# A change to a kernel

A Trainium2 kernel in Tile. Each change is traced through the code before it is run; then its result is given, and at the end why.

## The inputs

From the reference program:

~~~python
kernel_name = 'mk_gnn_preln_d1_gnn_r8_1a2732'
def setup_inputs(seed: int=0):
    np.random.seed(seed)
    _w = jnp.asarray
    def _rec_inputs():
        import jax
        import jax.numpy as jnp
        _gk = jax.random.key(seed)
        x = -0.0001394 + 0.9999 * jax.random.normal(jax.random.fold_in(_gk, 1), (6250, 768), jnp.float32)
        src = jax.random.randint(jax.random.fold_in(_gk, 2), (100000,), 0, 6250, jnp.int32)
        dst = jax.random.randint(jax.random.fold_in(_gk, 3), (100000,), 0, 6250, jnp.int32)
        _o = jnp.argsort(dst, stable=True)
        src = src[_o]
        dst = dst[_o]
        return (x, src, dst)
    x, src, dst = _rec_inputs()
    def _L0_gnn_setup():
        import jax, jax.numpy as jnp
        import numpy as np
        N = 6250
        E = 200000
        IN_DIM = 768
        HID = 256
        OUT_DIM = 768
        HEADS = 4
        NEG_SLOPE = 0.2
        def gat_conv(x, src, dst, W, a_src, a_dst, bias, heads):
            n = x.shape[0]
            h = (x @ W).reshape(n, heads, -1)
            alpha_s = (h * a_src[None]).sum(-1)
            alpha_d = (h * a_dst[None]).sum(-1)
            e = jax.nn.leaky_relu(alpha_s[src] + alpha_d[dst], NEG_SLOPE)
            m = jax.ops.segment_max(e, dst, num_segments=n)
            e = jnp.exp(e - m[dst])
            denom = jax.ops.segment_sum(e, dst, num_segments=n)
            alpha = e / (denom[dst] + 1e-16)
            out = jax.ops.segment_sum(h[src] * alpha[:, :, None], dst, num_segments=n)
            return out.reshape(n, -1) + bias
        key = jax.random.key(seed)
        ks = jax.random.split(key, 12)
        C1 = HID // HEADS
        x = jax.random.normal(ks[0], (N, IN_DIM), dtype=jnp.float32)
        edge_index = jax.random.randint(ks[1], (2, E), 0, N, dtype=jnp.int64)
        sc = lambda f: 1.0 / np.sqrt(f)
        W1 = jax.random.normal(ks[2], (IN_DIM, HEADS * C1), jnp.float32) * sc(IN_DIM)
        a_src1 = jax.random.normal(ks[3], (HEADS, C1), jnp.float32) * sc(C1)
        a_dst1 = jax.random.normal(ks[4], (HEADS, C1), jnp.float32) * sc(C1)
        b1 = jnp.zeros((HEADS * C1,), jnp.float32)
        W2 = jax.random.normal(ks[5], (HID, HID), jnp.float32) * sc(HID)
        a_src2 = jax.random.normal(ks[6], (1, HID), jnp.float32) * sc(HID)
        a_dst2 = jax.random.normal(ks[7], (1, HID), jnp.float32) * sc(HID)
        b2 = jnp.zeros((HID,), jnp.float32)
        Wm1 = jax.random.normal(ks[8], (HID, HID), jnp.float32) * sc(HID)
        bm1 = jnp.zeros((HID,), jnp.float32)
        Wm2 = jax.random.normal(ks[9], (HID, OUT_DIM), jnp.float32) * sc(HID)
        bm2 = jnp.zeros((OUT_DIM,), jnp.float32)
        return {'x': x, 'edge_index': edge_index, 'W1': W1, 'a_src1': a_src1, 'a_dst1': a_dst1, 'b1': b1, 'W2': W2, 'a_src2': a_src2, 'a_dst2': a_dst2, 'b2': b2, 'Wm1': Wm1, 'bm1': bm1, 'Wm2': Wm2, 'bm2': bm2}
    _L0_gnn_all = _L0_gnn_setup()
    _L0_gnn_in = {k: v for k, v in _L0_gnn_all.items() if k in ('W1', 'a_src1', 'a_dst1', 'b1', 'W2', 'a_src2', 'a_dst2', 'b2', 'Wm1', 'bm1', 'Wm2', 'bm2')}
    del _L0_gnn_all
    return {'x': x, 'src': src, 'dst': dst, 'L0_gnn_W1': _L0_gnn_in['W1'], 'L0_gnn_a_src1': _L0_gnn_in['a_src1'], 'L0_gnn_a_dst1': _L0_gnn_in['a_dst1'], 'L0_gnn_b1': _L0_gnn_in['b1'], 'L0_gnn_W2': _L0_gnn_in['W2'], 'L0_gnn_a_src2': _L0_gnn_in['a_src2'], 'L0_gnn_a_dst2': _L0_gnn_in['a_dst2'], 'L0_gnn_b2': _L0_gnn_in['b2'], 'L0_gnn_Wm1': _L0_gnn_in['Wm1'], 'L0_gnn_bm1': _L0_gnn_in['bm1'], 'L0_gnn_Wm2': _L0_gnn_in['Wm2'], 'L0_gnn_bm2': _L0_gnn_in['bm2']}
~~~

## The kernel

This version passes the check below. Parts that the changes do not touch are left out, as marked.

~~~python
from contextlib import ExitStack
from types import SimpleNamespace
import concourse.bass as bass
import concourse.tile as tile
from concourse import mybir
from concourse.bass import ds
from concourse.masks import make_identity
from concourse._compat import with_exitstack
F32 = mybir.dt.float32
BF16 = mybir.dt.bfloat16
I32 = mybir.dt.int32
U8 = mybir.dt.uint8
AF = mybir.ActivationFunctionType
ALU = mybir.AluOpType
AX = mybir.AxisListType
P = 128
N = 6250
E = 100000
IN_DIM = 768
HID = 256
OUT_DIM = 768
SLOPE = 0.2
EPS = 1e-5
BIG = 1e30
NT = -(-N // P)
NQ = 4 * NT
TPG = 4
NG = NQ
LEAD = 2 * P
EP = NG * TPG * P
NET = NG * TPG
FIRST = LEAD // P
LAST = -(-(LEAD + E) // P)
NU = NG // 2
AHEAD = 8
BY_ROWS = {"sync": (5, 32)}
SLACK = 7
PAD_DST = 1 << 20
LIMIT = 20.0
TPC = 8
CH = P * TPC
NCH = EP // CH
PAIR = 2 * P
SINGLE = {}
for name_, (rows_, _) in BY_ROWS.items():
    steps_ = -(-PAIR // rows_)
    SINGLE[name_] = range(steps_ + SLACK, NET // 2, steps_)
SINGLES = [k for r in SINGLE.values() for k in r]
# ... lines 49 to 71 left out
):
    nc = tc.nc
    KI = IN_DIM // P
    KH = HID // P
    def pool(name, bufs, **kw):
        return ctx.enter_context(tc.tile_pool(name=name, bufs=bufs, **kw))
# ... lines 78 to 80 left out
    ps = edges_stack.enter_context(tc.tile_pool(name="ps", bufs=2, space=bass.MemoryType.PSUM))
    def bcast(src, n, off=0):
        return bass.AP(tensor=src.tensor, offset=src.offset + off, ap=[[0, P], [1, n]])
    ident = const.tile([P, P], F32, name="ident")
    make_identity(nc, ident)
    iota = const.tile([P, P], F32, name="iota")
    nc.gpsimd.iota(iota, pattern=[[1, P]], base=0, channel_multiplier=0,
                   allow_small_or_imprecise_dtypes=True)
    pidx = const.tile([P, 1], F32, name="pidx")
    nc.gpsimd.iota(pidx, pattern=[[0, 1]], base=0, channel_multiplier=1,
                   allow_small_or_imprecise_dtypes=True)
    wbase = const.tile([P, NG, TPG], F32, name="wbase")
    nc.gpsimd.iota(wbase, pattern=[[32, NG], [0, TPG]], base=-64, channel_multiplier=0,
                   allow_small_or_imprecise_dtypes=True)
    iota_ps = ps.tile([P, P], F32, name="iota_ps", bufs=1)
    nc.vector.tensor_copy(iota_ps, iota)
    eps_c = const.tile([P, 1], F32, name="eps_c")
    nc.vector.memset(eps_c, EPS)
    idle = const.tile([P, 4 * P], BF16, name="idle")
    nc.vector.memset(idle, 0.0)
    ones_c = const.tile([P, 1], F32, name="ones_c")
    nc.vector.memset(ones_c, 1.0)
    keep = const.tile([P, 4], F32, name="keep")
# ... lines 104 to 106 left out
    src_i = const.tile([P, NET], I32, name="src_i")
    dst_f = const.tile([P, NET], F32, name="dst_f")
    dcol = const.tile([P, NET], F32, name="dcol")
    place_d = {layer: dram.tile([len(SINGLES), PAIR], I32, name=f"place_d{layer}") for layer in (1, 2)}
    dmod_d = dram.tile([NCH, CH], BF16, name="dmod_d")
    flags = const.tile([P, 4], F32, name="flags")
    heads = {1: 4, 2: 1}
    RW = {1: 4 * (HID // 4 + 1), 2: HID + 2}
    TW = {1: RW[1] + 4, 2: RW[2]}
    table, sd = {}, {}
    for layer, H in heads.items():
        table[layer] = dram.tile([NT * P, TW[layer]], F32, name=f"table{layer}")
        sd[layer] = const.tile([P, NT, 2 * H], F32, name=f"sd{layer}")
    def with_scores(ps, wp, W, WT, A, K, H, name):
        loaded = weights_in(wp, WT, A, K, H, name)
        w = wp.tile([P, K, HID + 2 * H], F32, name=name)
        nc.sync.dma_start(w[:, :, :HID], W.rearrange("(k p) f -> p k f", p=P))
        scores_in(ps, w, *loaded, K, H)
        return w
    def weights_in(wp, WT, A, K, H, name):
        a = wp.tile([P, KH, 2 * H], F32, name=f"{name}a")
        nc.scalar.dma_start(a, A.rearrange("(j p) h -> p j h", p=P))
        wt = wp.tile([P, KH, K * P], F32, name=f"{name}T")
        nc.sync.dma_start(wt, WT.rearrange("(j p) f -> p j f", p=P))
        return wt, a
    def scores_in(ps, w, wt, a, K, H):
        nc.vector.tensor_copy(w[:, :, HID:], scores(ps, wt, a, K, H))
    def scores(ps, wt, a, K, H):
        p = ps.tile([P, K, 2 * H], F32, name="aps", tag="e")
        for k in range(K):
            for j in range(KH):
                nc.tensor.matmul(p[:, k], wt[:, j, k * P:(k + 1) * P], a[:, j],
                                 start=(j == 0), stop=(j == KH - 1))
        return p
    def in_parts(eng, parts, f, a, b):
        eng.tensor_copy(parts[0], f)
        eng.tensor_sub(a, f, parts[0])
        eng.tensor_copy(parts[1], a)
        eng.tensor_sub(b, a, parts[1])
        eng.tensor_copy(parts[2], b)
    def runs(n):
        return [(a, b) for a, b in ((0, n // 16 * 16), (n // 16 * 16, n)) if a < b]
    def load_x(xp, i):
        n = min(P, N - i * P)
        t = xp.tile([P, IN_DIM], F32, name="xt", tag="xt")
        if n < P:
            nc.vector.memset(t, 0.0)
        for a, b in runs(n):
            nc.sync.dma_start(t[a:b], x[i * P + a:i * P + b])
        return t, n
    def heads_row(row):
        return row[:, :RW[1]].rearrange("p (h c) -> p h c", h=4)
    def edge_places(ones):
        dst_i = ones.tile([P, NET], I32, name="dst_i")
        dri = ones.tile([NCH, CH], I32, name="dri")
        for to, of in ((dst_i, dst_cols), (dri, dst_rows), (src_i, src_cols)):
# ... lines 163 to 165 left out
        for layer in bT:
# ... lines 167 to 169 left out
        b = ones.tile([P, OUT_DIM // P], F32, name="b")
# ... lines 171 to 173 left out
        drm = ones.tile([NCH, CH], BF16, name="drm")
# ... lines 175 to 183 left out
        some = ones.tile([n, PAIR], I32, name="some")
        at = 0
# ... lines 186 to 190 left out
        for layer in (1, 2):
# ... lines 192 to 195 left out
        bp = ones.tile([P, 3, OUT_DIM // P], BF16, name="bp")
        rest = ones.tile([P, 2, OUT_DIM // P], F32, name="brest")
# ... lines 198 to 201 left out
    bT = {layer: const.tile([P, KH], F32, name=f"bT{layer}") for layer in (1, 2)}
    gp = edges_stack.enter_context(tc.tile_pool(name="gathered", bufs=AHEAD + 2))
    rowsp = edges_stack.enter_context(tc.tile_pool(name="rows", bufs=3))
    maskp = edges_stack.enter_context(tc.tile_pool(name="masks", bufs=6))
    keptp = edges_stack.enter_context(tc.tile_pool(name="kept", bufs=1))
    kept = [keptp.tile([P, TW[1]], F32, name=f"kept{t}") for t in range(NT)]
    bm2_d = dram.tile([3, OUT_DIM], BF16, name="bm2_d")
    mask_d = dram.tile([NU * P, 8 * P], BF16, name="mask_d")
    edges_stack.enter_context(tc.manual_schedule())
    with tc.tile_pool(name="w1p", bufs=1) as wp, tc.tile_pool(name="x1", bufs=6) as xp, \
            tc.tile_pool(name="wk1", bufs=3) as wk, tc.tile_pool(name="once", bufs=1) as ones:
        xs, xTs, means, cents, rs = {}, {}, {}, {}, {}
        def fetch_x(i):
            xs[i], _ = load_x(xp, i)
        def fetch_xT(i):
            xTs[i] = xp.tile([P, KI, P], F32, name="xTt")
            nc.sync.dma_start(xTs[i], xT[i].rearrange("p (k n) -> p k n", k=KI))
        def moments(i):
            xt = xs.pop(i)
            stats = wk.tile([P, 2, nc.vector.BN_STATS_DIM], F32, name="stats")
            for j in range(2):
                nc.vector.bn_stats(stats[:, j], xt[:, j * 384:(j + 1) * 384])
            mv = wk.tile([P, 2], F32, name="mv")
            nc.vector.bn_aggr(mv, stats)
            std = wk.tile([P, 1], F32, name="std")
            nc.scalar.activation(std, mv[:, 1:2], AF.Sqrt, bias=eps_c)
            rstd = wk.tile([P, 1], F32, name="rstd", bufs=4)
            means[i] = mv, std, rstd
        def spread_means(i):
            mv, std, rstd = means[i]
            nc.vector.reciprocal(rstd, std)
            m_ps = ps.tile([P, P], F32, name="mean_ps", tag="n")
            nc.tensor.transpose(m_ps, mv[:, 0:1].to_broadcast([P, P]), ident)
            means[i] = m_ps, rstd
        def centre(i):
            m_ps, rstd = means.pop(i)
            c = wk.tile([P, KI, P], F32, name="cent", bufs=2)
            nc.vector.tensor_sub(c, xTs.pop(i), m_ps.unsqueeze(1).to_broadcast([P, KI, P]))
            r = wk.tile([P, KI, P], F32, name="r", bufs=2)
            nc.scalar.activation(r, c, AF.Relu)
            rs[i] = r, rstd
        def features1(i):
            r, rstd = rs.pop(i)
            h_ps = ps.tile([P, HID], F32, name="h_ps", tag="o", bufs=3)
            for k in range(KI):
                if (i, k) == (1, 2):
                    spread_means(2)
                nc.tensor.matmul(h_ps, r[:, k], w1[:, k], start=(k == 0), stop=(k == KI - 1))
            return h_ps, rstd
        def keep1(i, h_ps, rstd):
# ... lines 252 to 254 left out
            ha = wk.tile([P, 8, HID // 4], F32, name="ha", bufs=2)
# ... lines 256 to 259 left out
            else:
                nc.gpsimd.tensor_tensor(four, of, a1b, ALU.mult)
                for n in (HID // 8, HID // 16):
                    hb = wk.tile([P, 8, n], F32, name=f"ha{n}", bufs=2 if n > 16 else 4)
# ... lines 264 to 266 left out
        def scores1(i):
            nc.vector.tensor_reduce(sd[1][:, i], halves.pop(i), AX.X, ALU.add)
            nc.scalar.activation(kept[i][:, RW[1]:], sd[1][:, i, :4], AF.Copy)
        def store1(i):
            nc.sync.dma_start(table[1][i * P:(i + 1) * P], kept[i])
# ... lines 272 to 274 left out
        warm_ps = ps.tile([P, 4 * P], F32, name="warm_ps", tag="o", bufs=3)
        def warm(n):
            for _ in range(n):
                nc.tensor.matmul(warm_ps, idle[:, :P], idle, start=True, stop=True)
# ... lines 279 to 282 left out
        w1 = wp.tile([P, KI, HID], F32, name="w1")
# ... lines 284 to 288 left out
        a1b = wp.tile([P, 2, 4, HID // 4], F32, name="a1b")
# ... lines 290 to 334 left out
    def prepare(wk, layer, H):
        s, d = sd[layer][:, :, :H], sd[layer][:, :, H:]
        rho = wk.tile([P, NT, H], F32, name="rho")
        nc.scalar.activation(rho, d, AF.Exp, scale=SLOPE - 1.0)
        parts = wk.tile([P, NT, H, 3], BF16, name="parts")
        nc.vector.tensor_copy(parts[:, :, :, 0], rho)
        r1 = wk.tile([P, NT, H], F32, name="r1")
        nc.vector.tensor_sub(r1, rho, parts[:, :, :, 0])
        nc.vector.tensor_copy(parts[:, :, :, 1], r1)
        r2 = wk.tile([P, NT, H], F32, name="r2")
        nc.vector.tensor_sub(r2, r1, parts[:, :, :, 1])
        nc.vector.tensor_copy(parts[:, :, :, 2], r2)
        win = wk.tile([P, NG + 4, 3 * H], BF16, name="win")
        pv = parts.rearrange("p n h k -> p n (h k)").unsqueeze(2)
        for q in range(4):
            r = slice(32 * q, 32 * q + 32)
            to = win[r, q:q + NG].rearrange("p (n j) k -> p n j k", j=4)
            of = pv[r].to_broadcast([32, NT, 4, 3 * H])
            if q % 2:
                nc.scalar.activation(to, of, AF.Copy)
            else:
                nc.vector.tensor_copy(to, of)
        nc.vector.memset(win[64:96, 0:2], 0.0)
        nc.vector.memset(win[96:128, 0:3], 0.0)
        nc.vector.memset(win[0:32, NG:NG + 4], 0.0)
        e1 = wk.tile([P, NT, H], F32, name="e1")
        nc.scalar.activation(e1, s, AF.Exp)
        e2 = wk.tile([P, NT, H], F32, name="e2")
        nc.scalar.activation(e2, s, AF.Exp, scale=SLOPE)
        v = wk.tile([P, NT, H], F32, name="v")
        nc.vector.tensor_mul(v, e2, rho)
        own = wk.tile([P, NT, H], F32, name="own")
        nc.vector.tensor_max(own, v, e1)
        nc.vector.tensor_reduce(flags[:, layer - 1:layer], sd[layer].rearrange("p n k -> p (n k)"),
                                AX.X, ALU.max, apply_absolute_value=True)
        return SimpleNamespace(win=win, own=own)
    drow, mask = {}, {}
    def fetch_rows(r):
        if r < NET // 16:
            drow[r] = rowsp.tile([P, 16 * P], BF16, name="drow")
            nc.sync.dma_start(drow[r], bcast(dmod_d, 16 * P, r * 16 * P))
    def fetch_mask(u):
        if u < NU:
            mask[u] = maskp.tile([P, 8 * P], BF16, name="mask")
            nc.sync.dma_start(mask[u], mask_d[u * P:(u + 1) * P])
    def layer_edges(layer, H, node, pre, matched):
        C = HID // H
        with tc.tile_pool(name=f"eg{layer}", bufs=4) as eg, \
                tc.tile_pool(name=f"hw{layer}", bufs=8) as hwp, \
                tc.tile_pool(name=f"sum{layer}", bufs=4) as sums, \
                tc.tile_pool(name=f"sm{layer}", bufs=4) as sm:
            G, hot, e_ps, o_ps, single = {}, {}, {}, {}, {}
            def tiles(g):
                return range(max(TPG * g, FIRST) - TPG * g, min(TPG * g + TPG, LAST) - TPG * g)
            def gather(g):
                if not 0 <= g < NG:
                    return
                G[g] = gp.tile([P, TPG, max(TW.values())], F32, name="G")[:, :, :TW[layer]]
                for t in tiles(g):
                    k = TPG * g + t
                    if k // 2 in SINGLES:
                        continue
                    nc.gpsimd.indirect_dma_start(
                        out=G[g][:, t], out_offset=None, in_=table[layer],
                        in_offset=bass.IndirectOffsetOnAxis(ap=src_i[:, k:k + 1], axis=0))
            def fetch_singles(name):
                eng = getattr(nc, name)
                step, regs = BY_ROWS[name]
                W = 4 * TW[layer]
                of = table[layer].bitcast(U8).rearrange("n w -> (n w)").unsqueeze(0)
                def fetch_places(k):
                    t = eg.tile([1, PAIR], I32, name=f"place_{name}", bufs=2)
                    j = SINGLES.index(k)
                    nc.sync.dma_start(t, place_d[layer][j:j + 1])
                    return t
                places = [fetch_places(k) for k in SINGLE[name][:1]]
                for k, after in zip(SINGLE[name], [*SINGLE[name][1:], None]):
                    if after is not None:
                        places.append(fetch_places(after))
                    place = places.pop(0)
                    single[k] = eg.tile([P, 2, TW[layer]], F32, name=f"single_{name}", bufs=2)
# ... lines 416 to 427 left out
            def both(u):
                return tiles(2 * u)[0], TPG + tiles(2 * u + 1)[-1] + 1
            def make_mask(u):
                if not 0 <= u < NU:
                    return
                if layer == 2:
                    return fetch_mask(u + 1)
                a, b = (t * P for t in both(u))
                mask[u] = maskp.tile([P, 8 * P], BF16, name="mask")
                if u == 0:
                    nc.vector.memset(mask[u][:, :a], 0.0)
                at = u % 2 * 8 * P
                nc.vector.tensor_scalar(mask[u][:, a:b], drow[u // 2][:, at + a:at + b], pidx, None,
                                        ALU.is_equal)
                nc.sync.dma_start(mask_d[u * P:(u + 1) * P], mask[u])
            def make_hot(g):
                if layer == 2 or not 0 <= g < NG:
                    return
                T = tiles(g)
                k, n = TPG * g + T[0], len(T)
                hot[g] = eg.tile([P, TPG, P], F32, name="hot")
                nc.vector.tensor_tensor(
                    hot[g][:, T[0]:T[0] + n], iota_ps.unsqueeze(1).to_broadcast([P, n, P]),
                    dcol[:, k:k + n].unsqueeze(2).to_broadcast([P, n, P]), ALU.is_equal)
            def ranges(t):
                for u in (2 * t, 2 * t + 1):
                    a, b = both(u)
                    yield u, u % 2 * 8, a, b
            def meet(t):
                if t >= NT:
                    return
                e_ps[t] = ps.tile([P, 16, 6 * H], F32, name="e_ps", tag="e")
                for u, at, a, b in ranges(t):
                    m = mask.pop(u)
                    for k in range(a, b):
                        nc.tensor.matmul(e_ps[t][:, at + k, :3 * H], m[:, k * P:(k + 1) * P],
                                         pre.win[:, 2 * u + k // TPG + 1], start=True, stop=True)
            def join(t):
                if t >= NT:
                    return
                (_, _, a, _), (_, at, _, b) = ranges(t)
                T = slice(a, at + b)
                nc.vector.tensor_reduce(
                    e_ps[t][:, T, 3 * H:4 * H],
                    e_ps[t][:, T, :3 * H].rearrange("p t (h k) -> p t h k", k=3), AX.X, ALU.add)
            def pair(g, p):
                if 2 * p not in tiles(g):
                    return
                T = slice(2 * p, 2 * p + 2)
                Gp = single.pop(TPG // 2 * g + p, None)
                if Gp is None:
                    Gp = G[g][:, T]
                sc = Gp[:, :, RW[1]:] if layer == 1 else Gp[:, :, HID:HID + 1]
                e1 = sm.tile([P, 2, H], F32, name="e1")
                nc.scalar.activation(e1, sc, AF.Exp)
                e2 = sm.tile([P, 2, H], F32, name="e2")
                nc.scalar.activation(e2, sc, AF.Exp, scale=SLOPE)
                at = TPG * (g % 4) + 2 * p
                rho, v, w = (e_ps[g // 4][:, at:at + 2, k * H:(k + 1) * H] for k in range(3, 6))
                nc.vector.tensor_mul(v, e2, rho)
                if layer == 2:
                    w = sm.tile([P, 2, H], F32, name="w")
                    nc.vector.tensor_max(w, v, e1)
                    hw = hwp.tile([P, 2, P], F32, name="hw")
                    for t in range(2):
                        k = TPG * g + 2 * p + t
                        nc.vector.tensor_scalar(hw[:, t], iota_ps, dcol[:, k:k + 1], w[:, t],
                                                ALU.is_equal, ALU.mult)
                else:
                    nc.vector.tensor_max(w, v, e1)
                    hw = hwp.tile([P, 2, H, C + 1], F32, name="hw")
                    nc.vector.tensor_mul(
                        hw, Gp[:, :, :RW[1]].rearrange("p t (h c) -> p t h c", h=H),
                        w.unsqueeze(3).to_broadcast([P, 2, H, C + 1]))
                if g not in o_ps:
                    o_ps[g] = ps.tile([P, RW[layer]], F32, name="o_ps", tag="o", bufs=3)
                for t in range(2):
                    k = 2 * p + t
                    if layer == 2:
                        l, r = hw[:, t], Gp[:, t]
                    else:
                        l, r = hot[g][:, k], hw[:, t].rearrange("p h c -> p (h c)")
                    nc.tensor.matmul(o_ps[g], l, r[:, :RW[layer]], start=(k == tiles(g)[0]),
                                     stop=(k == TPG - 1))
            done, run, late = {}, {}, []
            def gather_up(g):
                if not 0 <= g < NG:
                    return
                acc = sums.tile([P, RW[layer]], F32, name="acc")
                last = g == NG - 1
                if g == 0:
                    nc.vector.tensor_copy(acc, o_ps.pop(g))
                else:
                    k = (g + 1) % 4
                    nc.vector.scalar_tensor_tensor(acc, run[0], ones_c if last else keep[:, k:k + 1],
                                                   o_ps.pop(g), ALU.mult, ALU.add)
                run[0] = acc
                t, q = divmod(g - 2, 4)
                if last:
                    late.append(node.steps(t, acc))
                elif 0 <= t < NT - 1:
                    if q == 0:
                        done[t] = sums.tile([P, RW[layer]], F32, name="sum", bufs=3)
                    r = slice(32 * q, 32 * q + 32)
                    nc.scalar.activation(done[t][r], acc[r], AF.Copy)
                    if q == 3:
                        late.append(node.steps(t, done.pop(t)))
            def advance(g):
                for _ in range(1 if g < NG - 4 else 2):
                    for step in list(late):
                        if next(step, 0) == 0:
                            late.remove(step)
            if layer == 1:
                for r in range(4):
# ... lines 542 to 550 left out
            for g in range(NG):
                t, j = divmod(g, 4)
                gather(g + AHEAD)
                pair(g, 0)
                advance(g)
                for f in by_rows:
                    next(f, None)
                make_hot(g + 1)
                if j == 0:
# ... lines 560 to 562 left out
                    meet(t + 1)
                elif j == 2:
                    node.ahead(t)
                else:
                    make_mask((g + 7) // 2)
                pair(g, 1)
                advance(g)
                for f in by_rows:
                    next(f, None)
                if j == 3:
                    join(t + 1)
                if g < NG - 3:
                    gather_up(g - 2)
                else:
                    if g == NG - 3:
                        gather_up(g - 2)
                    gather_up(g - 1)
                G.pop(g)
                hot.pop(g, None)
                if layer == 1 and g == NG - 3:
                    for k in range(5):
                        fetch_mask(k)
            gather_up(NG - 1)
            while late:
                advance(NG)
    def turn(o, p):
        for j in range(KH):
            nc.tensor.transpose(p[:, j], o[:, j * P:(j + 1) * P], ident)
    def straighten(wk, layer, p):
        rT = wk.tile([P, KH, P], F32, name="rT")
        for j in range(KH):
            nc.scalar.activation(rT[:, j], p[:, j], AF.Relu, bias=bT[layer][:, j:j + 1])
        return rT
    with tc.tile_pool(name="w2p", bufs=1) as wp, tc.tile_pool(name="wk2", bufs=2) as wk:
        w2 = []
        class Node1:
            mine = {}
            def prefetch(self, t):
                pass
            def ahead(self, t):
                C = HID // 4
                self.mine[t] = wk.tile([P, 4, C + 1], F32, name="mine")
                nc.vector.tensor_mul(self.mine[t], heads_row(kept[t]),
                                     pre1.own[:, t].unsqueeze(2).to_broadcast([P, 4, C + 1]))
            def steps(self, t, sum_):
                C = HID // 4
                all_ = wk.tile([P, 4, C + 1], F32, name="all_")
                nc.vector.tensor_add(all_, self.mine.pop(t), sum_.rearrange("p (h c) -> p h c", h=4))
                rden = wk.tile([P, 4], F32, name="rden")
                nc.vector.reciprocal(rden, all_[:, :, C])
                o = wk.tile([P, HID], F32, name="o")
                nc.vector.tensor_mul(o.rearrange("p (h c) -> p h c", h=4), all_[:, :, :C],
                                     rden.unsqueeze(2).to_broadcast([P, 4, C]))
                p = ps.tile([P, KH, P], F32, name="tp", tag="n")
                turn(o, p)
                for _ in range(4):
                    yield 1
                rT = straighten(wk, 1, p)
                h_ps = ps.tile([P, HID + 2], F32, name="h_ps", tag="n")
                for k in range(KH):
                    nc.tensor.matmul(h_ps, rT[:, k], w2[0][:, k], start=(k == 0), stop=(k == KH - 1))
                for _ in range(4):
                    yield 1
                row = kept[t][:, :TW[2]]
                nc.scalar.activation(row[:, :HID + 1], h_ps[:, :HID + 1], AF.Copy)
                nc.vector.memset(row[:, HID + 1:], 1.0)
                nc.sync.dma_start(table[2][t * P:(t + 1) * P], row)
                nc.scalar.activation(sd[2][:, t], h_ps[:, HID:], AF.Copy)
        with tc.tile_pool(name="pre1", bufs=1) as pre:
            pre1 = prepare(pre, 1, 4)
            layer_edges(1, 4, Node1(), pre1,
                        lambda: w2.append(with_scores(ps, wp, W2, W2T, A2, KH, 1, "w2")))
    with tc.tile_pool(name="wmp", bufs=1) as wp, tc.tile_pool(name="x3", bufs=4) as xp, \
            tc.tile_pool(name="wk3", bufs=2) as wk, tc.tile_pool(name="pre2", bufs=1) as pre:
        wm1 = wp.tile([P, KH, HID], F32, name="wm1")
        wm2 = wp.tile([P, KH, OUT_DIM], F32, name="wm2")
        bm1c = wp.tile([P, KH], F32, name="bm1c")
        bm2r = wp.tile([3, OUT_DIM], BF16, name="bm2r")
        ones_r = wp.tile([3, P], BF16, name="ones_r")
        half = OUT_DIM // 2
        pre2 = SimpleNamespace()
        bad_i = const.tile([1, 1], I32, name="bad_i")
        def matched():
            vars(pre2).update(vars(prepare(pre, 2, 1)))
            nc.scalar.dma_start(wm1, Wm1.rearrange("(k p) f -> p k f", p=P))
            nc.scalar.dma_start(wm2, Wm2.rearrange("(k p) f -> p k f", p=P))
            with nc.allow_non_contiguous_dma(reason="256 numbers"):
                nc.scalar.dma_start(bm1c, bm1.rearrange("(k p) -> p k", p=P))
            nc.scalar.dma_start(bm2r, bm2_d)
            nc.vector.memset(ones_r, 1.0)
        def hold(ok):
            bad = ok.tile([P, 4], F32, name="bad")
            rel = ok.tile([P, NET], F32, name="rel")
            nc.vector.tensor_sub(rel, dst_f, wbase.rearrange("p g t -> p (g t)"))
            nc.vector.tensor_reduce(flags[:, 2:3], rel, AX.X, ALU.min)
            far = ok.tile([P, NET], F32, name="far")
            nc.vector.tensor_scalar(far, dst_f, float(N), -float(PAD_DST), ALU.is_ge, ALU.mult)
            rel2 = ok.tile([P, NET], F32, name="rel2")
            nc.vector.tensor_add(rel2, rel, far)
            nc.vector.tensor_reduce(flags[:, 3:4], rel2, AX.X, ALU.max)
            nc.vector.tensor_scalar(bad[:, 0:2], flags[:, 0:2], LIMIT, None, ALU.is_gt)
            nc.vector.tensor_scalar(bad[:, 2:3], flags[:, 2:3], 0.0, None, ALU.is_lt)
            nc.vector.tensor_scalar(bad[:, 3:4], flags[:, 3:4], float(P), None, ALU.is_ge)
            n_ps = ps.tile([1, 4], F32, name="n_ps", tag="n")
            nc.tensor.matmul(n_ps, ones_c, bad, start=True, stop=True)
            n_sb = ok.tile([1, 1], F32, name="n_sb")
            nc.vector.tensor_reduce(n_sb, n_ps, AX.X, ALU.add)
            nc.vector.tensor_scalar(bad_i, n_sb, 1.0, None, ALU.min)
        class Node2:
            xs = {}
            def prefetch(self, t):
                for i in (t - 1, t) if t == NT - 1 else (t - 1,) if t else ():
                    n = min(P, N - i * P)
                    self.xs[i] = xp.tile([P, IN_DIM], F32, name="xt", tag="xt"), n
                    for a, b in runs(n):
                        nc.sync.dma_start(self.xs[i][0][a:b], x[i * P + a:i * P + b])
                if t == 3:
                    with tc.tile_pool(name="ok", bufs=1) as ok:
                        hold(ok)
                if t == 6:
                    pre2.is_bad = nc.values_load(bad_i, min_val=0, max_val=1)
            def ahead(self, t):
                pass
            def steps(self, t, sum_):
                n = min(P, N - t * P)
                all_ = wk.tile([P, RW[2]], F32, name="all_")
                nc.vector.scalar_tensor_tensor(all_, kept[t][:, :RW[2]], pre2.own[:, t], sum_,
                                               ALU.mult, ALU.add)
                rden = wk.tile([P, 1], F32, name="rden")
                nc.vector.reciprocal(rden, all_[:, HID + 1:])
                yield 1
                o = wk.tile([P, HID], F32, name="o")
                nc.scalar.activation(o, all_[:, :HID], AF.Copy, scale=rden)
                p, m_ps = ps.tile([P, 2, KH, P], F32, name="tp", tag="n").rearrange("p s k n -> s p k n")
                turn(o, p)
                for _ in range(3):
                    yield 1
                rT = straighten(wk, 2, p)
                for j in range(KH):
                    for k in range(KH):
                        nc.tensor.matmul(m_ps[:, j], wm1[:, k, j * P:(j + 1) * P], rT[:, k],
                                         start=(k == 0), stop=(k == KH - 1))
                for _ in range(3):
                    yield 1
                mT = wk.tile([P, KH, P], F32, name="mT")
                for j in range(KH):
                    nc.scalar.activation(mT[:, j], m_ps[:, j], AF.Relu, bias=bm1c[:, j:j + 1])
                xt, n = self.xs.pop(t)
                y = wk.tile([P, 2, half], F32, name="y")
                for s in range(2):
                    if s == 0 or t == NT - 1:
                        y_ps = ps.tile([P, half], F32, name="y_ps", tag="n")
                    nc.tensor.matmul(y_ps, ones_r, bm2r[:, s * half:(s + 1) * half],
                                     start=True, stop=False)
                    for j in range(KH):
                        nc.tensor.matmul(y_ps, mT[:, j], wm2[:, j, s * half:(s + 1) * half],
                                         start=False, stop=(j == KH - 1))
                    for _ in range(3):
                        yield 1
                    nc.vector.tensor_add(y[:n, s], y_ps[:n], xt[:n, s * half:(s + 1) * half])
                    if t == NT - 1:
                        for a, b in runs(n):
                            nc.sync.dma_start(out[t * P + a:t * P + b, s * half:(s + 1) * half],
                                              y[a:b, s])
                if t < NT - 1:
                    nc.sync.dma_start(out[t * P:t * P + n], y[:n].rearrange("p s f -> p (s f)"))
# ... lines 729 to 732 left out
def general(ctx, tc, v):
    nc = tc.nc
    KH = HID // P
    const, dram, bcast, ident, sd, table = (
        v[k] for k in ("const", "dram", "bcast", "ident", "sd", "table"))
    NTP = NT + 1
    RWG = 4 * (HID // 4 + 1)
    with ExitStack() as own:
        def pool(name, bufs, **kw):
            return own.enter_context(tc.tile_pool(name=name, bufs=bufs, **kw))
        keepp = pool("gen", 1)
        sm = pool("gsm", 1)
        wk = pool("gwk", 1)
        ps = pool("gps", 2, space=bass.MemoryType.PSUM)
        gdram = pool("gdram", 1, space=bass.MemoryType.DRAM)
        pidx = keepp.tile([P, 2], F32, name="gpidx")
        nc.gpsimd.iota(pidx, pattern=[[P, 2]], base=0, channel_multiplier=1,
                       allow_small_or_imprecise_dtypes=True)
        iota2 = keepp.tile([P, 2 * P], F32, name="giota2")
        nc.gpsimd.iota(iota2, pattern=[[1, 2 * P]], base=0, channel_multiplier=0,
                       allow_small_or_imprecise_dtypes=True)
        first = keepp.tile([P, NTP], F32, name="gfirst")
        nc.gpsimd.iota(first, pattern=[[P, NTP]], base=0, channel_multiplier=0,
                       allow_small_or_imprecise_dtypes=True)
        dstf_d = gdram.tile([NCH, CH], F32, name="dstf_d")
        ends = keepp.tile([P, 2], F32, name="ends")
        with tc.tile_pool(name="gonce", bufs=1) as ones:
            dri = ones.tile([NCH, CH], I32, name="gdri")
            nc.sync.dma_start(dri, v["dst_rows"])
            drf = ones.tile([NCH, CH], F32, name="gdrf")
# ... lines 763 to 765 left out
            far = ones.tile([NCH, CH], F32, name="gfar")
            nc.vector.tensor_scalar(far, drf, float(N), -float(PAD_DST), ALU.is_ge, ALU.mult)
            real = ones.tile([NCH, CH], F32, name="greal")
            nc.vector.tensor_add(real, drf, far)
            nc.vector.tensor_reduce(ends[:NCH, 1:2], real, AX.X, ALU.max)
        ends_i = keepp.tile([P, 2], I32, name="ends_i")
        nc.vector.tensor_copy(ends_i[:NCH], ends[:NCH])
        ends_t = keepp.tile([P, 2], I32, name="ends_t")
        nc.vector.tensor_scalar(ends_t[:NCH], ends_i[:NCH], 7, None, ALU.arith_shift_right)
        lohi_d = gdram.tile([NCH, 2], I32, name="lohi_d")
        nc.sync.dma_start(lohi_d, ends_t[:NCH])
        lohi = keepp.tile([1, NCH, 2], I32, name="lohi")
        nc.sync.dma_start(lohi, bass.AP(tensor=lohi_d.tensor, offset=lohi_d.offset,
                                        ap=[[0, 1], [2, NCH], [1, 2]]))
        acc = keepp.tile([P, NTP, RWG], F32, name="gacc")
        nc.gpsimd.memset(acc[:, NT], 0.0)
        st = keepp.tile([P, NTP, 2, 4], F32, name="gst")
        nc.gpsimd.memset(st[:, NT], 0.0)
        def keep_nodes(layer, H, i):
            C = HID // H
            if layer == 1:
                nc.sync.dma_start(acc[:, i], table[1][i * P:(i + 1) * P, :RWG])
            else:
                nc.sync.dma_start(acc[:, i, :HID], table[2][i * P:(i + 1) * P, :HID])
                nc.vector.memset(acc[:, i, HID:HID + 1], 1.0)
            nc.vector.tensor_copy(st[:, i, :, :H], sd[layer][:, i].rearrange("p (k h) -> p k h", k=2))
        def chunk(layer, H, c, b):
            C = HID // H
            idx = sm.tile([P, TPC], I32, name="idx")
            nc.sync.dma_start(idx, v["src_cols"][:, ds(c * TPC, TPC)])
            di = sm.tile([P, TPC], I32, name="di")
            nc.sync.dma_start(di, v["dst_cols"][:, ds(c * TPC, TPC)])
            df = sm.tile([P, TPC], F32, name="df")
            nc.vector.tensor_copy(df, di)
            TWl = v["TW"][layer]
            G = wk.tile([P, TPC, TWl], F32, name="G", tag="G")
# ... lines 802 to 806 left out
            s_in = sm.tile([P, H, TPC], F32, name="s_in")
            nc.scalar.activation(s_in, sc.rearrange("p t h -> p h t"), AF.Copy)
            s_ps = ps.tile([P, P], F32, name="s_ps", tag="tp")
            nc.tensor.transpose(s_ps[:H * TPC], s_in.rearrange("p h t -> p (h t)"), ident)
            s_sb = sm.tile([H * TPC, P], F32, name="s_sb")
            nc.scalar.activation(s_sb, s_ps[:H * TPC], AF.Copy)
            s_d = gdram.tile([H * TPC, P], F32, name="s_d", tag=f"s_d{layer}")
            nc.sync.dma_start(s_d, s_sb)
            drow = wk.tile([P, CH], F32, name="drow", tag="drow")
            nc.scalar.dma_start(drow, bcast(dstf_d[ds(c, 1)], CH))
            base = sm.tile([P, 1], F32, name="base")
            nc.vector.tensor_copy(base, first[:, ds(b, 1)])
            nid = sm.tile([P, 2], F32, name="nid")
            nc.vector.tensor_scalar(nid, pidx, base, None, ALU.add)
            drel = sm.tile([P, TPC], F32, name="drel")
            nc.vector.tensor_scalar(drel, df, base, None, ALU.subtract)
            mask = wk.tile([P, 2, CH], F32, name="mask", tag="mask")
            pen = wk.tile([P, 2, CH], BF16, name="pen", tag="pen")
# ... lines 825 to 827 left out
            hot = wk.tile([P, TPC, 2 * P], F32, name="hot", tag="hot")
            for t in range(TPC):
                nc.vector.tensor_scalar(hot[:, t], iota2, drel[:, t:t + 1], None, ALU.is_equal)
            top = sm.tile([P, 2, H], F32, name="top")
            junk = wk.tile([P, CH], F32, name="junk", tag="junk")
            for h in range(H):
                S = wk.tile([P, CH], F32, name="S", tag="S")
# ... lines 835 to 839 left out
            was = sm.tile([P, 2, 2, H], F32, name="was")
            nc.vector.tensor_copy(was, st[:, ds(b, 2), :, :H])
            new = sm.tile([P, 2, H], F32, name="new")
            nc.vector.tensor_max(new, was[:, :, 0], top)
            both = sm.tile([P, 2, 2, H], F32, name="both")
            nc.vector.tensor_add(both[:, :, 0], was[:, :, 0], was[:, :, 1])
            nc.vector.tensor_add(both[:, :, 1], new, was[:, :, 1])
            m = sm.tile([P, 2, 3, H], F32, name="m")
# ... lines 848 to 852 left out
            fall = sm.tile([P, 2, H], F32, name="fall")
            nc.vector.tensor_sub(fall, m[:, :, 0], m[:, :, 1])
            fade = sm.tile([P, 2, H], F32, name="fade")
            nc.scalar.activation(fade, fall, AF.Exp)
            e_ps = ps.tile([P, TPC, 2, H], F32, name="e_ps", tag="mm")
# ... lines 858 to 861 left out
            z = sm.tile([P, TPC, H], F32, name="z")
            nc.vector.tensor_add(z, sc, e_ps[:, :, 1])
            l = sm.tile([P, TPC, H], F32, name="l")
            nc.vector.scalar_tensor_tensor(l, z, SLOPE, z, ALU.mult, ALU.max)
            d = sm.tile([P, TPC, H], F32, name="d")
            nc.vector.tensor_sub(d, l, e_ps[:, :, 0])
            dn = sm.tile([P, TPC, H], F32, name="dn")
            nc.vector.tensor_scalar(dn, d, 0.0, None, ALU.min)
            wt = sm.tile([P, TPC, H], F32, name="wt")
            nc.scalar.activation(wt, dn, AF.Exp)
            hw = wk.tile([P, TPC, H, C + 1], F32, name="hw", tag="hw")
# ... lines 873 to 878 left out
            kept = wk.tile([P, 2, RWG], F32, name="kept", tag="kept")
# ... lines 880 to 883 left out
            for w in range(2):
                o_ps = ps.tile([P, RWG], F32, name="o_ps", tag="o")
# ... lines 886 to 891 left out
        def edges(layer, H):
            with tc.For_i(0, NCH) as c:
                lo = nc.values_load(lohi[:, ds(c, 1), 0], min_val=0, max_val=NT - 1)
                hi = nc.values_load(lohi[:, ds(c, 1), 1], min_val=0, max_val=NT - 1)
                with tc.For_i(lo, hi + 1, 2) as b_any:
                    chunk(layer, H, c, nc.s_assert_within(b_any, 0, NT - 1))
        def turned(layer, H, i):
            C = HID // H
            av = acc[:, i, :H * (C + 1)].rearrange("p (h c) -> p h c", h=H)
            den = sm.tile([P, H], F32, name="den")
            nc.vector.tensor_scalar(den, av[:, :, C], 1e-16, None, ALU.add)
            rden = sm.tile([P, H], F32, name="rden")
            nc.vector.reciprocal(rden, den)
            o = wk.tile([P, HID], F32, name="o")
            nc.vector.tensor_mul(o.rearrange("p (h c) -> p h c", h=H), av[:, :, :C],
                                 rden.unsqueeze(2).to_broadcast([P, H, C]))
            p = ps.tile([P, KH, P], F32, name="tp", tag="tp")
            for j in range(KH):
                nc.tensor.transpose(p[:, j], o[:, j * P:(j + 1) * P], ident)
            rT = wk.tile([P, KH, P], F32, name="rT")
# ... lines 912 to 918 left out
        for i in range(NT):
            rT = turned(1, 4, i)
            h_ps = ps.tile([P, HID + 2], F32, name="h_ps", tag="mm")
            for k in range(KH):
                nc.tensor.matmul(h_ps, rT[:, k], w2[:, k], start=(k == 0), stop=(k == KH - 1))
            row = wk.tile([P, v["TW"][2]], F32, name="row2")
# ... lines 925 to 931 left out
        wm1 = keepp.tile([P, KH, HID], F32, name="gwm1")
        nc.sync.dma_start(wm1, v["Wm1"].rearrange("(k p) f -> p k f", p=P))
        wm2 = keepp.tile([P, KH, OUT_DIM], F32, name="gwm2")
        nc.sync.dma_start(wm2, v["Wm2"].rearrange("(k p) f -> p k f", p=P))
        bm1c = keepp.tile([P, KH], F32, name="gbm1c")
        with nc.allow_non_contiguous_dma(reason="256 numbers"):
            nc.sync.dma_start(bm1c, v["bm1"].rearrange("(k p) -> p k", p=P))
        bm2b = keepp.tile([P, OUT_DIM], F32, name="gbm2b")
        nc.sync.dma_start(bm2b, bcast(v["bm2"], OUT_DIM))
        half = OUT_DIM // 2
        for i in range(NT):
# ... lines 943 to 945 left out
            m_ps = ps.tile([P, KH, P], F32, name="m_ps", tag="mm")
# ... lines 947 to 950 left out
            mT = wk.tile([P, KH, P], F32, name="mT")
            for j in range(KH):
                nc.scalar.activation(mT[:, j], m_ps[:, j], AF.Relu, bias=bm1c[:, j:j + 1])
            y = wk.tile([P, 2, half], F32, name="y")
            for s in range(2):
                y_ps = ps.tile([P, half], F32, name="y_ps", tag="e")
# ... lines 957 to 961 left out
def kernel(**inputs):
# ... lines 963 to 969 left out
    def by_head(*vectors):
        H, C = vectors[0].shape
        a = np.zeros((H * C, len(vectors) * H), np.float32)
        for k, vec in enumerate(vectors):
            for h in range(H):
                a[h * C:(h + 1) * C, k * H + h] = vec[h]
        return a
# ... lines 977 to 993 left out
    args = [nc.dram_tensor(name, a.shape, mybir.dt.from_np(a.dtype), kind="ExternalInput").ap()
            for name, a in arrays.items()]
    args.append(nc.dram_tensor("out_0", (N, OUT_DIM), F32, kind="ExternalOutput").ap())
# ... lines 997 to 1001 left out
~~~

## The check

Each version is built for the chip and then run in the instruction-level simulator with its race detector on. The run must end, and the outputs must be finite and agree with the reference within bounds. A version can fail by a data race, a semaphore race, a deadlock, NaN or inf, wrong values, a read of memory that it has not written, or a refusal by the build. The simulator fills memory that was never written with NaN and refuses most reads of bytes that still belong to an earlier tile. Tile gives a tile its slot at its first write; tiles of one tag take their slots in the order in which the code first writes them, while other ready work may be reordered; a deadlock over slots is found when the kernel is built.

## Change 1, to the kernel above

~~~diff
--- before.py
+++ after.py
@@ -369,6 +369,12 @@
                                 AX.X, ALU.max, apply_absolute_value=True)
         return SimpleNamespace(win=win, own=own)
     drow, mask = {}, {}
+    at_end = []
+    def rest(n):
+        k = 0
+        while k < (1 if at_end else n):
+            k += 1
+            yield 1
     def fetch_rows(r):
         if r < NET // 16:
             drow[r] = rowsp.tile([P, 16 * P], BF16, name="drow")
@@ -509,7 +515,11 @@
                         l, r = hot[g][:, k], hw[:, t].rearrange("p h c -> p (h c)")
                     nc.tensor.matmul(o_ps[g], l, r[:, :RW[layer]], start=(k == tiles(g)[0]),
                                      stop=(k == TPG - 1))
-            done, run, late = {}, {}, []
+            def stay_warm(n):
+                if layer == 1:
+                    for _ in range(n):
+                        nc.tensor.matmul(idle_ps[0], idle[:, :P], idle, start=True, stop=True)
+            done, run, late, idle_ps = {}, {}, [], []
             def gather_up(g):
                 if not 0 <= g < NG:
                     return
@@ -533,7 +543,7 @@
                     if q == 3:
                         late.append(node.steps(t, done.pop(t)))
             def advance(g):
-                for _ in range(1 if g < NG - 4 else 2):
+                for _ in range(2 if NG - 4 <= g < NG - 2 else 1):
                     for step in list(late):
                         if next(step, 0) == 0:
                             late.remove(step)
@@ -550,8 +560,12 @@
             join(0)
             for g in range(NG):
                 t, j = divmod(g, 4)
+                if g == NG - 2:
+                    at_end.append(g)
                 gather(g + AHEAD)
                 pair(g, 0)
+                if g >= NG - 2:
+                    gather_up(g - 1)
                 advance(g)
                 for f in by_rows:
                     next(f, None)
@@ -565,26 +579,33 @@
                     node.ahead(t)
                 else:
                     make_mask((g + 7) // 2)
+                if g == NG - 3:
+                    idle_ps.append(ps.tile([P, 4 * P], F32, name="idle_ps", tag="e"))
+                if g >= NG - 3:
+                    stay_warm(3)
                 pair(g, 1)
                 advance(g)
                 for f in by_rows:
                     next(f, None)
                 if j == 3:
                     join(t + 1)
-                if g < NG - 3:
+                if g < NG - 2:
                     gather_up(g - 2)
-                else:
-                    if g == NG - 3:
-                        gather_up(g - 2)
+                if g == NG - 3:
                     gather_up(g - 1)
+                if NG - 3 <= g < NG - 1:
+                    stay_warm(3)
                 G.pop(g)
                 hot.pop(g, None)
                 if layer == 1 and g == NG - 3:
                     for k in range(5):
                         fetch_mask(k)
             gather_up(NG - 1)
+            advance(NG)
+            stay_warm(4)
             while late:
                 advance(NG)
+            at_end.clear()
     def turn(o, p):
         for j in range(KH):
             nc.tensor.transpose(p[:, j], o[:, j * P:(j + 1) * P], ident)
@@ -615,14 +636,12 @@
                                      rden.unsqueeze(2).to_broadcast([P, 4, C]))
                 p = ps.tile([P, KH, P], F32, name="tp", tag="n")
                 turn(o, p)
-                for _ in range(4):
-                    yield 1
+                yield from rest(4)
                 rT = straighten(wk, 1, p)
                 h_ps = ps.tile([P, HID + 2], F32, name="h_ps", tag="n")
                 for k in range(KH):
                     nc.tensor.matmul(h_ps, rT[:, k], w2[0][:, k], start=(k == 0), stop=(k == KH - 1))
-                for _ in range(4):
-                    yield 1
+                yield from rest(4)
                 row = kept[t][:, :TW[2]]
                 nc.scalar.activation(row[:, :HID + 1], h_ps[:, :HID + 1], AF.Copy)
                 nc.vector.memset(row[:, HID + 1:], 1.0)
@@ -668,6 +687,13 @@
             n_sb = ok.tile([1, 1], F32, name="n_sb")
             nc.vector.tensor_reduce(n_sb, n_ps, AX.X, ALU.add)
             nc.vector.tensor_scalar(bad_i, n_sb, 1.0, None, ALU.min)
+        def start_y(s, y_ps=None, last=False):
+            if y_ps is None and last:
+                y_ps = ps.tile([P, half], F32, name="y_ps", tag="o", bufs=3)
+            elif y_ps is None:
+                y_ps = ps.tile([P, half], F32, name="y_ps", tag="n")
+            nc.tensor.matmul(y_ps, ones_r, bm2r[:, s * half:(s + 1) * half], start=True, stop=False)
+            return y_ps
         class Node2:
             xs = {}
             def prefetch(self, t):
@@ -695,30 +721,32 @@
                 nc.scalar.activation(o, all_[:, :HID], AF.Copy, scale=rden)
                 p, m_ps = ps.tile([P, 2, KH, P], F32, name="tp", tag="n").rearrange("p s k n -> s p k n")
                 turn(o, p)
-                for _ in range(3):
-                    yield 1
+                last = t == NT - 1
+                if last:
+                    y_pss = [start_y(s, last=True) for s in range(2)]
+                yield from rest(3)
                 rT = straighten(wk, 2, p)
                 for j in range(KH):
                     for k in range(KH):
                         nc.tensor.matmul(m_ps[:, j], wm1[:, k, j * P:(j + 1) * P], rT[:, k],
                                          start=(k == 0), stop=(k == KH - 1))
-                for _ in range(3):
-                    yield 1
+                yield from rest(3)
                 mT = wk.tile([P, KH, P], F32, name="mT")
                 for j in range(KH):
                     nc.scalar.activation(mT[:, j], m_ps[:, j], AF.Relu, bias=bm1c[:, j:j + 1])
                 xt, n = self.xs.pop(t)
                 y = wk.tile([P, 2, half], F32, name="y")
                 for s in range(2):
-                    if s == 0 or t == NT - 1:
-                        y_ps = ps.tile([P, half], F32, name="y_ps", tag="n")
-                    nc.tensor.matmul(y_ps, ones_r, bm2r[:, s * half:(s + 1) * half],
-                                     start=True, stop=False)
+                    if last:
+                        y_ps = y_pss[s]
+                    elif s == 0:
+                        y_ps = start_y(s)
+                    else:
+                        start_y(s, y_ps)
                     for j in range(KH):
                         nc.tensor.matmul(y_ps, mT[:, j], wm2[:, j, s * half:(s + 1) * half],
                                          start=False, stop=(j == KH - 1))
-                    for _ in range(3):
-                        yield 1
+                    yield from rest(3)
                     nc.vector.tensor_add(y[:n, s], y_ps[:n], xt[:n, s * half:(s + 1) * half])
                     if t == NT - 1:
                         for a, b in runs(n):
~~~

### Trace

1. Hunks in order.
 - `at_end`, `rest(n)`: Python generator state, no buffer.
 - `stay_warm(n)`: layer 1 matmuls from `idle` into `idle_ps[0]`; `idle_ps` joins the lists.
 - `advance`: two passes only for g in 192..193, else one.
 - Main loop: `at_end.append(g)` at g = 194; `gather_up(g - 1)` moved to after `pair(g, 0)` for g >= 194. It touches `o_ps` (tag "o"), `acc`, `run`, `done`.
 - Second half: `idle_ps` tile [P, 512] F32, tag "e", at g = 193; `stay_warm(3)` at two places; the old `gather_up` branches reshaped.
 - Tail: `advance(NG)`, `stay_warm(4)`, drain, `at_end.clear()`.
 - Node1: yields become `rest(4)`.
 - `start_y`: bias matmul; a tile of tag "o" for the last node, else "n".
 - Node2: `last`, `y_pss`, `rest(3)`, and the y loop chooses its tile.

2. Constants: NT = 49, NG = NQ = 196, NET = 784, FIRST = 2, LAST = ceil(100256/128) = 784. So `tiles(195)` = 0..3, and every late group has four tiles and two pairs.

3. Is every `gather_up` still called once and in order? At g = 192: `gather_up(190)`. At g = 193: `g < NG - 2` gives 191, then `g == NG - 3` gives 192. At g = 194 after `pair(194, 0)`: 193. At g = 195 after `pair(195, 0)`: 194. After the loop: 195. No number is missed or doubled. `keep` column and `run[0]` depend only on g and order, so the values are unchanged.

4. Is `o_ps[g-1]` complete when read? At g = 194, `o_ps[193]` was stopped at k = 3 in `pair(193, 1)`, before. At g = 195 the same holds for 194. Tag "o" has 3 slots: at `pair(194, 0)` the live ones are 193 and 194, as 192 was read at g = 193. At `pair(195, 0)` they are 194 and 195. The vector read of `o_ps[193]` waits for matmuls whose `hw` came from earlier vector work, so no cycle.

5. Node creation: `t, q = divmod(g - 2, 4)`. `gather_up(193)` gives t = 47, q = 3, so `steps(47)` joins before the first advance of g = 194. `gather_up(194)` gives t = 48, q = 0, outside `0 <= t < NT - 1`. `gather_up(195)` is `last` and makes node 48 from `acc`. All 49 nodes are made.

6. Could `rest` drop a stage or end a generator early? `while k < (1 if at_end else n)` with k = 0 yields at least once. A generator suspended at k = 1 when `at_end` fills resumes with 1 < 1 false and goes on to its next stage. Stages are only brought nearer; none is skipped. `next(step, 0)` gives 1 at a yield and 0 at exhaustion. `at_end.clear()` closes layer 1, so layer 2 starts with full rests.

7. Layer 1, tag "n" (2 slots). Node 46 is made at the end of g = 191; advances 1..4 fall in g = 192, 5..8 in g = 193 (two passes, two calls). It holds `p`, then `h_ps` from advance 5. At g = 194, first advance: node 46 leaves `rest(4)` and reads `h_ps`, ending; node 47 writes `tp`. Second: node 47 does `straighten` and `h_ps`. At g = 195 it writes its row and `sd[2][:, 47]`. After the loop node 48 does `tp`, then `h_ps`, then its row. There are never more than two live, and `late` keeps the older first.

8. Does `self.mine.pop(t)` find its tile? `ahead(47)` ran at g = 190. `ahead(48)` runs at g = 194, j = 2, after node 47 popped `mine[47]` in the preceding advance; node 48 starts after the loop. `mine` has two slots from `wk` and both stay legal. The row written into `kept[t]` comes after `ahead(t)` read it.

9. `idle_ps` in tag "e", two slots. At g = 193, `e_ps[48]` is live to g = 195 since `rho, v, w` are in it. `e_ps[47]` had its last use in `pair(191, 1)`. `meet(49)` returns at once. So `idle_ps` takes the freed slot while `e_ps[48]` keeps the other. The first idle matmul waits for vector reads that precede it in code and depend on no later matmul: no deadlock. Size is 512 x 4 = 2048 bytes, one bank. PSUM banks: iota_ps 1, e 2, n 2, o 3 = 8, unchanged.

10. Do the idle matmuls harm anything? Operands are `idle[:, :P]` (bf16, memset) and `idle` [P, 512], with `start=True`. The Trainium skill's PSUM page states that clearing covers only the bank written, on the quadrants touched, so the open `o_ps[193]` group, in its own bank, keeps its bits. Nobody reads `idle_ps`. Matmuls complete in order, so the repeated writes are ordered. Layer 2's later "e" tile has to wait for these writes.

11. In layer 2 `idle_ps` is created and `stay_warm` does nothing. A slot is given at first write, so the unwritten tile takes none. Whether the builder objects to an untouched tile is not shown by the code; nothing printed indicates that it would.

12. Layer 2, tag "n". Node 45's `mT` and `y_ps` come at its advance 8 (g = 191). With 4 advances in g = 192 it reaches 12, and ends at 14, in the first call of g = 193. Node 46: `tp` at advance 2, `m_ps` at 5, `y_ps` at 8 (end of g = 193), after node 45 freed its `y_ps`. At g = 194: node 46 adds s = 0, starts s = 1; node 47 does `all_`. Next call: node 46 ends, then node 47 writes `tp` in the slot of node 46's `tp`. At g = 195: node 47 does `m_ps`, then `mT` and `y_ps`. After the loop: node 47 adds s = 0 while node 48 does `all_`; then node 47 ends and node 48 writes `tp`. Two live at most.

13. The two `y_pss` tiles, tag "o", bufs=3. They are first written after `gather_up(195)`, the last reader of `o_ps`. Three slots serve two tiles of 384 x 4 = 1536 bytes, and no later "o" tile is needed in this layer. Suspicion: two open accumulation groups with transposes and `m_ps` matmuls between. The hazard in the Trainium skill's PSUM page needs the same bank and quadrant; here each y tile has its own bank, and `tp` a third. Each group gets start from `start_y`, two `start=False` matmuls, stop at j = 1.

14. Bias operands: `ones_r` [3, P] and `bm2r` [3, 768] are filled in `matched` (its call is left out, but `pre2.own`, which earlier nodes read, is filled there too). For t < 48, s = 0 calls `start_y(0)` for a new "n" tile, and s = 1 calls `start_y(1, y_ps)` to rewrite it. That rewrite follows `nc.vector.tensor_add(y[:n, s], ...)` in code, and Tile orders the write after that read. Same sequence as before.

15. Other buffers and names. `xs` for 47 and 48 come from `prefetch(48)` (the caller is left out, and `meet` beside it runs at j = 0, g = 192); node 47 pops at g = 195. `xp` has 4 slots. `wk` tags have 2 slots; `y` for 47 is stored while 48 fills the other. `rest` inside `edge_places` is that function's local and does not replace the generator. `half`, `ones_r` and `bm2r` exist in `start_y`'s scope; `last` is set before use.

16. Weighing: no fault found. The riskiest new access is the idle write to a tag "e" bank while `e_ps[48]` is in use; it closes on `if t >= NT: return` in `meet`, which leaves the second slot free. Next are the early `y_pss` banks, closed by `gather_up(NG - 1)` coming before node 48's steps. The small remaining doubt is the unwritten tile in layer 2. The forecast is a pass.

Verdict before the run: it passes the check (chance of passing: 90 in 100).

### Result

The version passed the check. It also gave the right result on a Trainium2 chip.

## Why change 1 passed

A near version deadlocked:

~~~text
DeadlockException: Deadlock detected!
Tile y_ps_33717 (needed by I-33718, InstMatmult from kernel.py::693) is waiting for a slot of tag 'n' of pool 'ps' (bufs=2); all of that tag's slots are held by tp_33712, y_ps_33715.
If the tiles on a line above must be live at the same time, raise bufs= for their tag or give some of them another tag.
  line 1023, in kernel: with tile.TileContext(nc) as tc:
~~~

From that version to this one:

~~~diff
--- before.py
+++ after.py
@@ -688,6 +688,8 @@
             nc.vector.tensor_reduce(n_sb, n_ps, AX.X, ALU.add)
             nc.vector.tensor_scalar(bad_i, n_sb, 1.0, None, ALU.min)
-        def start_y(s, y_ps=None):
-            if y_ps is None:
+        def start_y(s, y_ps=None, last=False):
+            if y_ps is None and last:
+                y_ps = ps.tile([P, half], F32, name="y_ps", tag="o", bufs=3)
+            elif y_ps is None:
                 y_ps = ps.tile([P, half], F32, name="y_ps", tag="n")
             nc.tensor.matmul(y_ps, ones_r, bm2r[:, s * half:(s + 1) * half], start=True, stop=False)
@@ -722,5 +724,5 @@
                 last = t == NT - 1
                 if last:
-                    y_pss = [start_y(s) for s in range(2)]
+                    y_pss = [start_y(s, last=True) for s in range(2)]
                 yield from rest(3)
                 rT = straighten(wk, 2, p)
~~~

The tightest place is the end of layer 2, where node 48 opens both output groups early with `y_pss = [start_y(s, last=True) for s in range(2)]`. Its own `tp` tile of tag "n" is still needed: `turn` has just written it, and `straighten` and the `m_ps` matmuls use it only after the rest.

Tag "n" has `bufs=2`, so `tp` and two `y_ps` tiles would need three slots. The near version calls `start_y(s)` there, so both `y_ps` tiles take tag "n". Its build reports that `y_ps_33717` waits while `tp_33712, y_ps_33715` hold all slots. Neither can be released: `y_ps_33715` is finished only after `mT`, which comes from `tp`'s bank, and that work stands in the code behind the first write of `y_ps_33717`, an order that each engine keeps here under `tc.manual_schedule()`.

The line `y_ps = ps.tile([P, half], F32, name="y_ps", tag="o", bufs=3)` moves both tiles to tag "o". Node 48 is made by `gather_up(NG - 1)`, which takes the last `o_ps` tile, so three slots serve two tiles. PSUM stays at 1 + 2 + 2 + 3 = 8 banks, one bank per y tile. The slot rule comes from the stated Tile behaviour and the message. The separate banks keep the two open groups from clearing each other's bits, by the Trainium skill's PSUM page.

The trace in hindsight. The forecast was right. Step 13 decided it: both `y_pss` tiles sit in tag "o" after its last `o_ps` reader, and the near version's message confirms that tag "n" could not hold them beside `tp`. Step 12's recount holds: node 47 ends before node 48 writes `tp`, so at most two "n" tiles are live. One detail of step 13 is false: no transposes stand between the two open groups' matmuls, because `turn(o, p)` comes before `start_y` and node 47 has already ended; only the `m_ps` matmuls lie between. Its conclusion is unaffected. The pass settles step 11's doubt: layer 2's `idle_ps`, created but never written, was accepted. It also supports step 9 on the "e" slot. Step 14 leaned on the left-out call of `matched`, and step 15 on the left-out caller of `prefetch`. Step 16 ranked the idle write above the early y tiles; no run shows a fault at the idle write, while the near version did deadlock on the y tiles.

To carry over. When a change opens PSUM accumulation tiles earlier, count the tiles of their tag that are still needed at that point, including an operand tile whose readers come later in the code. If they exceed `bufs`, check that another tag has slots whose last readers come before the new tiles' first writes.
